# A change to a kernel

A Trainium2 kernel in raw Bass. Each change is traced through the code before it is run; then its result is given, and at the end why.

## The inputs

From the reference program:

~~~python
kernel_name = 'mk_adj_preln_d2_adj_r2_764b65'
~~~

The reference program's inputs, by name, type and shape:

~~~text
x: float32 [16, 512, 256]
adj: float32 [16, 512, 512]
L0_gnn_W1: float32 [512, 256]
L0_gnn_b1: float32 [512]
L0_gnn_gamma: float32 [512]
L0_gnn_beta: float32 [512]
L0_gnn_W2: float32 [256, 512]
L0_gnn_b2: float32 [256]
L1_gnn_Wv: float32 [256, 256]
L1_gnn_bv: float32 [256]
L1_gnn_aw: float32 [512, 1]
L1_gnn_ab: float32 [1]
L1_gnn_Wk: float32 [3, 256, 256]
L1_gnn_bk: float32 [3, 256]
~~~

## The kernel

This version passes the check below. Parts that the changes do not touch are left out, as marked.

~~~python
from contextlib import ExitStack
import math
import concourse.bass as bass
from concourse import mybir
P = 128
F32 = mybir.dt.float32
F32R = mybir.dt.float32r
I32 = mybir.dt.int32
ALU = mybir.AluOpType
ACT = mybir.ActivationFunctionType
FIRST_WAIT = 13
EPS_LN = 1e-5
EPS_ROW = 1e-12
SLOPE = 0.2
MID = (1.0 + SLOPE) / 2
ARM = (1.0 - SLOPE) / 2
class Step:
    def __init__(self, k4, par, k=None, batches=None):
        self.k4 = k4
        self.par = par
        self.k = k
        have = (lambda d: True) if k is None else (lambda d: 0 <= k + d < batches)
        self.here, self.prev, self.prev2, self.next, self.next2 = (have(d) for d in (0, -1, -2, 1, 2))
def at(s, ahead, tile=3):
    return s.k4 + (4 * ahead + tile + 1)
# ... lines 26 to 29 left out
def wait(eng, sem, value):
    if not isinstance(value, int) or value > 0:
        eng.wait_ge(sem, value)
def run_steps(eng, batches, body, setup=None):
    last = batches - 2
# ... lines 35 to 45 left out
def build(nc, x, adj, adj_t, w1_t, b1, gamma, beta, w2_t, b2, wv_t, bv, aw, ab, wk, bk, out):
    NB, C, D = x.shape
    HID = w1_t.shape[1]
    TI = C // P
    TD = D // P
# ... lines 51 to 54 left out
    with ExitStack() as ctx:
        def sb(name, shape, dt):
            return ctx.enter_context(nc.sbuf_tensor(name, [P] + shape, dt))
        def sem(name):
            return ctx.enter_context(nc.semaphore(name))
        ps0 = ctx.enter_context(nc.psum_tensor("ps0", [P, 4, 512], F32))
        ps1 = ctx.enter_context(nc.psum_tensor("ps1", [P, 4, 512], F32))
# ... lines 62 to 64 left out
        inc = sb("inc", [2, TI, C], F32R)
# ... lines 66 to 71 left out
        part_a = sb("part_a", [4, 512], F32R)
# ... lines 73 to 82 left out
        p_lo = sb("p_lo", [TI, D], F32R)
# ... lines 84 to 86 left out
        e_sb = sb("e_sb", [TI, C], F32)
        hw = sb("hw", [C], F32)
        a_hi = sb("a_hi", [TI, C], F32R)
        a_lo = sb("a_lo", [TI, C], F32R)
# ... lines 91 to 109 left out
        sj = sb("sj", [TI], F32)
# ... lines 111 to 113 left out
        si = sb("si", [TI], F32)
# ... lines 115 to 120 left out
        ident = sb("ident", [P], F32)
# ... lines 122 to 154 left out
        pe_m, pe_u, pe_z, pe_nt, pe_y, pe_g, pe_o = (
            sem(n) for n in ("pe_m", "pe_u", "pe_z", "pe_nt", "pe_y", "pe_g", "pe_o"))
        pe_xt, pe_y2, pe_si, pe_y10, pe_p, pe_v = (
# ... lines 158 to 160 left out
        ac_xl, ac_v, ac_xt, ac_y2, ac_abs, ac_er, ac_exp, ac_a, ac_y10, ac_p = (
            sem(n) for n in ("ac_xl", "ac_v", "ac_xt", "ac_y2", "ac_abs", "ac_er", "ac_exp", "ac_a", "ac_y10", "ac_p"))
        po_xb, h_hi_made, h_lo_made, po_skip, po_out, po_y0, po_plo, po_glo = (
            sem(n) for n in ("po_xb", "h_hi_made", "h_lo_made", "po_skip", "po_out", "po_y0",
                             "po_plo", "po_glo"))
        dv_inc, dv_inct, dv_hw, dv_a, dv_alo = (sem(n) for n in ("dv_inc", "dv_inct", "dv_hw", "dv_a", "dv_alo"))
        dv_bec, dv_be, dv_mlo, dv_ulo, dv_dn, dv_z, dv_ntlo, dv_ylo, dv_g, dv_x1 = (
# ... lines 168 to 172 left out
        dv_ahi, dv_vx = sem("dv_ahi"), sem("dv_vx")
        dv_dnt = [sem(f"dv_dnt{i}") for i in range(4)]
        dv_xtlo, dv_y2lo, dv_si, dv_sj, dv_ric, dv_ri, dv_p, dv_v, dv_glo, dv_out = (
            sem(n) for n in ("dv_xtlo", "dv_y2lo", "dv_si", "dv_sj", "dv_ric", "dv_ri", "dv_p", "dv_v",
                             "dv_glo",
                             "dv_out"))
        def f32(ap):
            return ap.bitcast(F32)
# ... lines 181 to 185 left out
        def glo(s, ahead, tile=3):
# ... lines 187 to 195 left out
        def _(sp):
# ... lines 197 to 199 left out
            def load_w_row(s, ahead):
                row = adj_first[bass.ds(s.k4 + 4 * ahead, 1)].broadcast_to([P, C])
                sp.dma_start(w_row[:, :], row).then_inc(ld_wr, 16)
# ... lines 203 to 211 left out
            sp.dma_start(w1_f, w1_t.rearrange("(c p) n -> p c n", p=P)).then_inc(ld_w1, 16)
            sp.dma_start(b2_row[:, :], rows(b2, D)).then_inc(ld_b2, 16)
            sp.dma_start(w2_f, w2_t.rearrange("(c p) n -> p c n", p=P)).then_inc(ld_w2, 16)
# ... lines 215 to 233 left out
            def step(s):
# ... lines 235 to 256 left out
                if s.next and s.k != 0:
                    wait(sp, dv_inc, at(s, 1, 1))
                    load_adj(s, 1, 1)
                    wait(sp, dv_a, at(s, -1))
# ... lines 261 to 267 left out
            sp.wait_ge(st_out, 16 * (NB - 1 + TI))
        @block.gpsimd
        def _(pool):
# ... lines 271 to 276 left out
            pool.memset(ident[:, :], 0.0).then_inc(su_pool, 1)
            pool.wait_ge(su_pool, 2)
            pool.affine_select(out=ident[:, :], in_=ident[:, :], compare_op=ALU.not_equal, fill=1.0, base=0,
                               pattern=[[-1, P]], channel_multiplier=1).then_inc(su_pool, 1)
            pool.memset(f32(y2_hi[:, :, D:D2]), 1.0).then_inc(su_pool, 1)
            def rs_of_pair(s, lo_t):
                hi_t = lo_t + 2
                wait(pool, dv_mvx, at(s, 1, hi_t - 1))
                pool.tensor_scalar(v_x[:, lo_t:hi_t], mv_x[:, lo_t:hi_t, 1], EPS_LN, 1.0, ALU.add,
                                   ALU.mult).then_inc(po_vx, 2)
# ... lines 287 to 289 left out
            def rs_of_x(s):
                lo_t, hi_t = (0 if s.next else TI), (2 * TI if s.prev else TI)
                wait(pool, dv_mvx, at(s, 1))
                pool.tensor_scalar(v_x[:, lo_t:hi_t], mv_x[:, lo_t:hi_t, 1], EPS_LN, 1.0, ALU.add,
                                   ALU.mult).then_inc(po_vx, 4)
# ... lines 295 to 297 left out
            def h_hi_of(s, t):
                pool.tensor_scalar(h_hi[:, t, 0:D], h_f[:, t, :], 1.0, 0.0, ALU.mult,
                                   ALU.add).then_inc(h_hi_made, 1)
            def h_lo_of(s, t):
                wait(pool, h_hi_made, at(s, 1, t))
                pool.tensor_tensor(h_lo[:, t, :], h_f[:, t, :], f32(h_hi[:, t, 0:D]),
                                   ALU.subtract).then_inc(h_lo_made, 1)
            def skip_of(s, t):
                o = 1 - s.par
                wait(pool, ac_hf, at(s, 1, t))
# ... lines 308 to 315 stand in the diff
                if s.next:
                    wait(pool, pe_m, at(s, 0))
                    for t in range(TI):
                        skip_of(s, t)
                        h_hi_of(s, t)
                        h_lo_of(s, t)
            def step(s):
# ... lines 323 to 332 left out
                if s.next and s.k != -1:
                    wait(pool, ld_x, dma_at(s, 0))
                    wait(pool, dv_x1, at(s, -1))
                    for c in range(TI):
                        pool.tensor_tensor(skip[:, o, c, :], xin[:, c, :], b2_row[:, :], ALU.add).then_inc(po_xb, 1)
                if s.k not in (-1, 0):
                    h_parts(s)
                if s.prev2 and s.prev:
                    for t in range(TI - 1):
                        wait(pool, ac_v, at(s, -2, t))
                        pool.tensor_tensor(x1[:, q, t, :], y10[:, t, D:], x1[:, q, t, :], ALU.add).then_inc(po_out, 1)
                if s.here:
                    wait(pool, dv_mvr, at(s, 0))
                    pool.tensor_scalar(v_r[:, :], mv_r[:, :, 1], EPS_LN, 1.0, ALU.add, ALU.mult).then_inc(po_vr, 4)
                    wait(pool, po_vr, at(s, 0))
                    pool.tensor_tensor(rs_r[:, :], v_r[:, :], minus_half[:, 0:TI], ALU.pow).then_inc(po_rsr, 4)
                if s.prev2 and s.prev:
                    for t in range(TI - 1, TI):
                        wait(pool, ac_v, at(s, -2, t))
                        pool.tensor_tensor(x1[:, q, t, :], y10[:, t, D:], x1[:, q, t, :], ALU.add).then_inc(po_out, 1)
# ... lines 353 to 359 left out
                if s.prev and s.here:
                    wait(pool, dv_alo, at(s, -1))
                    y0_of(s)
                if s.here and s.next:
                    for t in range(TI):
                        wait(pool, ac_g, at(s, 0, t))
                        pool.tensor_tensor(g_lo[:, t, :], g_f[:, t, :], f32(g_hi[:, t, :]),
                                           ALU.subtract).then_inc(po_glo, 1)
                if s.k == 0:
                    pool.wait_ge(dv_inct, 2 * TI)
                    for t in range(TI):
                        skip_of(s, t)
                    pool.wait_ge(su_wkhi, 1)
                    wait(pool, dv_x1, at(s, 0))
# ... lines 374 to 386 stand in the diff
                        pool.wait_ge(dv_vx, h + 1)
                        pool.tensor_tensor(rs_x[:, pair], v_x[:, pair], minus_half[:, pair],
                                           ALU.pow).then_inc(po_rsx, 2)
            def setup():
                pool.wait_ge(dv_inct, TI)
                pool.wait_ge(ld_b2, 16)
                for c in range(TI):
                    pool.wait_ge(ld_x0[c // 2], 16)
                    pool.tensor_tensor(skip[:, 0, c, :], xin[:, c, :], b2_row[:, :], ALU.add).then_inc(po_xb, 1)
                for c in range(TI):
                    pool.wait_ge(po_xb, c + 1)
                    pool.wait_ge(ac_hf, c + 1)
                    pool.tensor_tensor(skip[:, 0, c, :], skip[:, 0, c, :], h_f[:, c, :],
                                       ALU.add).then_inc(po_skip, 1)
# ... lines 401 to 404 left out
                pool.tensor_tensor(bk_row[:, :], bk_f[:, 0, :], bk_f[:, 1, :], ALU.add).then_inc(su_rows, 1)
                pool.wait_ge(su_rows, 2)
                pool.tensor_tensor(bk_row[:, :], bk_row[:, :], bk_f[:, 2, :], ALU.add).then_inc(su_rows, 1)
# ... lines 408 to 410 left out
        def _(act):
# ... lines 412 to 426 left out
            def step(s):
                q, o = s.par, 1 - s.par
                if s.here:
                    for d in range(TD):
                        wait(act, pe_u, at(s, 0, 2 * d + 1))
                        act.activation(part_a[:, d, :], ps0[:, d, :], ACT.Copy).then_inc(ac_u, 2)
# ... lines 433 to 446 left out
                def xt_of(t):
                    if s.prev:
                        wait(act, pe_xt, at(s, -1, 2 * t + 1))
                        act.activation(xt_hi[:, t * 512:(t + 1) * 512], ps0[:, t, :], ACT.Copy).then_inc(ac_xt, 2)
# ... lines 451 to 460 left out
                def relu_v(t):
                    if s.prev2 and s.prev:
                        wait(act, dv_v, at(s, -2, t))
                        act.activation(y10[:, t, D:], y10[:, t, D:], ACT.Relu).then_inc(ac_v, 1)
                def y2_of(t):
                    if s.prev:
                        wait(act, pe_y2, at(s, -1, t))
                        act.activation(y2_hi[:, t, 0:D], ps0[:, (t + 2) % 4, 0:D], ACT.Copy).then_inc(ac_y2, 1)
# ... lines 469 to 480 left out
                else:
                    act.wait_ge(su_w2, 1)
                    act.activation(w2_hi[:, :, :], w2_c[:, :, :], ACT.Copy).then_inc(su_w2hi, 1)
# ... lines 484 to 487 left out
                if s.k == 0:
                    act.wait_ge(su_pe, 1)
                    act.activation(c_e[:, :], ps1[:, 2, 0:1], ACT.Identity, bias=ab_c[:, :]).then_inc(su_c, 1)
                    act.activation(c0_row[:, :], ps1[:, 0, 0:D], ACT.Copy).then_inc(su_c, 1)
                    act.activation(wk_f[:, :, D:D2], ps1[:, 1, 0:2 * TD].rearrange("p (a b) -> p a b", a=TD),
                                   ACT.Copy).then_inc(su_wk, 1)
                    act.wait_ge(su_c, 1)
                    act.activation(c_e[:, :], ps1[:, 2, 1:2], ACT.Identity, bias=c_e[:, :]).then_inc(su_c, 1)
# ... lines 496 to 505 left out
                def spread(t):
                    if s.prev:
                        if t == 0:
                            wait(act, pe_si, at(s, -1))
                            wait(act, dv_sj, at(s, -1))
                            wait(act, dv_alo, at(s, -2))
                        bank = (t + 2) % 4
                        act.activation(e_sb[:, t, :], ps1[:, 0, :], ACT.Abs, bias=sj[:, bank:bank + 1]).then_inc(ac_abs, 1)
                def exp(t):
                    if s.prev:
                        wait(act, ac_abs, at(s, -1, t))
                        bank = (t + 2) % 4
                        act.activation(e_sb[:, t, :], e_sb[:, t, :], ACT.Exp, bias=sj_mid[:, bank:bank + 1],
                                       scale=ARM).then_inc(ac_exp, 1)
                def eps_of_rows():
                    if s.prev:
                        for h in range(2):
                            act.activation(er[:, 2 * h:2 * h + 2], si[:, 2 - 2 * h:4 - 2 * h], ACT.Exp,
                                           bias=ln_eps[:, :], scale=-MID).then_inc(ac_er, 2)
                def y10_out(t):
                    if s.prev:
                        wait(act, po_out, at(s, -2, t))
                        if t == 0:
                            wait(act, po_plo, at(s, -2))
                        wait(act, pe_y10, at(s, -1, t))
                        act.activation(y10[:, t, :], ps1[:, (t + 1) % 4, :], ACT.Copy).then_inc(ac_y10, 1)
                def nt_hi(t):
                    if s.here:
                        wait(act, pe_nt, at(s, 0, t))
                        act.activation(part_a[:, t, :], ps0[:, t, :], ACT.Copy).then_inc(ac_nt, 1)
                def hi_of_a(t):
                    if s.prev:
                        wait(act, dv_a, at(s, -1, t))
                        act.activation(a_hi[:, t, :], e_sb[:, t, :], ACT.Copy).then_inc(ac_a, 1)
                if s.prev and not s.here:
                    spread(0)
                    spread(1)
                    exp(0)
                    spread(2)
# ... lines 545 to 554 stand in the diff
                    for t in range(TI):
                        wait(act, dv_p, at(s, -1, t))
                        act.activation(p_hi[:, t, :], y10[:, t, 0:D], ACT.Copy).then_inc(ac_p, 1)
                    return
                def y_hi(t):
                    if s.here:
# ... lines 561 to 563 left out
                        act.activation(part_a[:, t, 0:D], ps1[:, (t + 1) % 4, 0:D], ACT.Copy,
# ... lines 565 to 571 left out
                def p_hi_of():
                    if s.prev:
                        for t in range(TI):
                            wait(act, dv_p, at(s, -1, t))
                            act.activation(p_hi[:, t, :], y10[:, t, 0:D], ACT.Copy).then_inc(ac_p, 1)
                def g_hi_of():
                    if s.here:
                        for t in range(TI):
                            wait(act, dv_g, at(s, 0, t))
                            act.activation(g_hi[:, t, :], g_f[:, t, :], ACT.Copy).then_inc(ac_g, 1)
# ... lines 582 to 598 left out
                if s.k == 0:
# ... lines 600 to 607 left out
                    act.activation(wk_hi[:, :, :], wk_f, ACT.Copy).then_inc(su_wkhi, 1)
                    return
                y_hi(0)
                hi_of_a(1)
                y_hi(1)
                hi_of_a(2)
# ... lines 614 to 616 left out
                hi_of_a(3)
                if s.k == -1:
                    m_hi()
                    act.wait_ge(ld_w1, 16)
                    for d in range(TD):
                        act.activation(w1_hi[:, d, :], w1_f[:, d, :], ACT.Copy).then_inc(su_w1hi, 1)
                elif s.next:
                    m_hi()
# ... lines 625 to 632 stand in the diff
            def mm(dst, stationary, moving, first, last):
                return pe.matmul(dst, stationary, moving, start=first, stop=last, skip_group_check=True)
            def col(t):
                return slice(t * P, (t + 1) * P)
            pe.wait_ge(su_pool, 3)
            for _ in range(FIRST_WAIT):
                mm(ps1[:, 3, 0:P], ident[:, :], ident[:, :], True, True)
            pe.wait_ge(su_ones, 3)
            def mean_of_beta():
                pe.wait_ge(su_gb, 2)
                for c in range(TH):
                    mm(ps1[:, 0, 0:D], beta_f[:, c, :], w2_f[:, c, :], c == 0, c == TH - 1)
# ... lines 645 to 659 left out
            def step(s):
                q, o = s.par, 1 - s.par
                if s.here:
                    if s.k != 0:
                        wait(pe, dv_inct, at(s, 0))
                    for d in range(TD):
                        if s.prev2:
                            wait(pe, dv_p, at(s, -2, d))
                        for e in range(TI):
# ... lines 669 to 672 left out
                            mm(ps0[:, d, :], part_b[:, e, d * P:(d + 1) * P], inct[:, q, e, :], e == 0, False)
                            last = mm(ps0[:, d, :], part_b[:, e, D + d * P:D + (d + 1) * P], inct[:, q, e, :],
                                      False, e == TI - 1)
                        last.then_inc(pe_u, 2)
                def v_tile(s, t, ps):
                    if s.prev2:
                        for j in range(TI):
                            if t == 0:
                                wait(pe, po_plo, at(s, -2, j))
                            mm(ps[:, t, 0:D], a_hi[:, j, col(t)], p_hi[:, j, :], j == 0, False)
                            mm(ps[:, t, 0:D], a_hi[:, j, col(t)], p_lo[:, j, :], False, False)
# ... lines 684 to 693 stand in the diff
                    return mm(ps0[:, t, 0:D2], a_lo[:, j, col(t)], y2_hi[:, j, :], False, j == TI - 1)
                if s.prev2 and s.here:
                    wait(pe, dv_x1, at(s, -1))
# ... lines 697 to 719 stand in the diff
                            mean_of_gamma()
                        for d in range(TD):
                            if t == 0:
                                wait(pe, dv_ulo, at(s, 0, 2 * d + 1))
                            if t == 0 and d == 0 and s.prev2:
                                wait(pe, dv_p, at(s, -2))
                            if s.k == 0 and t == 0:
                                pe.wait_ge(su_w1lo, d + 1)
                            u_hi, u_lo = part_a[:, d, col(t)], part_a[:, TD + d, col(t)]
                            mm(ps0[:, t, :], u_hi, w1_hi[:, d, :], d == 0, False)
                            mm(ps0[:, t, :], u_hi, w1_lo[:, d, :], False, False)
                            last = mm(ps0[:, t, :], u_lo, w1_hi[:, d, :], False, d == TD - 1)
# ... lines 732 to 735 left out
                if s.prev:
                    if s.here:
                        wait(pe, ac_xl, at(s, -1))
                    for t in range(2):
                        if s.here:
                            wait(pe, dv_z, at(s, 0, t))
                        else:
                            wait(pe, dv_v, at(s, -2, t))
                            wait(pe, ac_xl, at(s, -1, 2 * t + 1))
                        for j in range(2):
                            for d in range(TD):
                                last = pe.transpose(ps0[:, t, col(2 * j + d)], xl[:, 2 * t + j, col(d)],
                                                    ident[:, :])
                        last.then_inc(pe_xt, 2)
# ... lines 750 to 755 stand in the diff
                    for t in range(TI):
                        bank = (t + 2) % 4
                        if s.here and t < 2:
                            wait(pe, dv_z, at(s, 0, bank))
                        wait(pe, dv_xtlo, at(s, -1, t | 1))
                        for d in range(TD):
                            xt = slice((2 * t + d) * P, (2 * t + d + 1) * P)
                            mm(ps0[:, bank, 0:D2], xt_hi[:, xt], wk_hi[:, d, 0:D2], d == 0, False)
# ... lines 764 to 790 stand in the diff
                        wait(pe, dv_y2lo, at(s, -1))
                        wait(pe, dv_sj, at(s, -1))
                    for t in range(TI):
                        wait(pe, ac_relu, at(s, 0, t))
                        for c in range(TH):
                            last = pe.transpose(ps0[:, t, col(c)], r_sb[:, t, col(c)], ident[:, :])
                        last.then_inc(pe_nt, 1)
                y10_tile(2)
                y10_tile(3)
                if s.here:
# ... lines 801 to 803 left out
                    for t in range(TI):
                        wait(pe, dv_ntlo, at(s, 0, t))
                        if s.prev:
                            wait(pe, ac_y10, at(s, -1, t))
                        bank = (t + 1) % 4
# ... lines 809 to 824 left out
                def m_stage():
                    wait(pe, dv_inc, at(s, 1))
                    wait(pe, h_lo_made, at(s, 1))
                    for t in range(TI):
                        for i in range(TI):
                            mm(ps0[:, t, 0:D2], inc[:, o, i, col(t)], h_hi[:, i, :], i == 0, False)
                            last = mm(ps0[:, t, 0:D], inc[:, o, i, col(t)], h_lo[:, i, :], False, i == TI - 1)
                        last.then_inc(pe_m, 1)
                def g_stage():
                    for t in range(TI):
                        for i in range(TI):
                            if t == 0:
                                wait(pe, dv_ylo, at(s, 0, i))
                            mm(ps1[:, (t + 1) % 4, 0:D], inc[:, q, i, col(t)], part_a[:, i, 0:D], i == 0, False)
# ... lines 839 to 844 stand in the diff
                        if s.next:
                            wait(pe, dv_mlo, at(s, 1, t))
                        else:
                            wait(pe, dv_ntlo, at(s, 0, t))
                        for j in range(TI):
                            if t == 0:
                                wait(pe, ac_a, at(s, -1, j))
                            mm(ps0[:, t, 0:D2], a_hi[:, j, col(t)], y2_hi[:, j, :], j == 0, False)
                            mm(ps0[:, t, 0:D], a_hi[:, j, col(t)], y2_lo[:, j, :], False, False)
                        for j in range(TI):
                            if t == 0:
                                wait(pe, dv_alo, at(s, -1, j))
                            last = mm(ps0[:, t, 0:D2], a_lo[:, j, col(t)], y2_hi[:, j, :], False, j == TI - 1)
                        last.then_inc(pe_p, 1)
# ... lines 859 to 869 stand in the diff
                                wait(pe, ac_a, at(s, -1, j))
                                wait(pe, dv_alo, at(s, -1, j))
                            last = p_part(t, j)
                        last.then_inc(pe_p, 1)
                if s.k == -1:
                    m_first()
                elif s.k == 0:
                    g_stage()
                    m_stage()
                elif s.next:
                    m_stage()
# ... lines 881 to 891 stand in the diff
                    for t in range(TI):
                        for e in range(TI):
                            if t == 0:
                                wait(pe, *glo(s, 0, e))
                            mm(ps1[:, (t + 1) % 4, 0:D], inct[:, q, e, col(t)], g_hi[:, e, :], e == 0, False)
                            last = mm(ps1[:, (t + 1) % 4, 0:D], inct[:, q, e, col(t)], g_lo[:, e, :], False,
                                      e == TI - 1)
                        last.then_inc(pe_o, 1)
            run_steps(pe, NB, step)
        @block.vector
        def _(dve):
            def step(s):
                q, o = s.par, 1 - s.par
                def stats_x(t, ahead):
                    if s.next2 if ahead == 2 else s.next:
                        if s.k == -1:
                            dve.wait_ge(ld_x0[t // 2], 16)
                        elif t == 0:
                            wait(dve, ld_x, dma_at(s, ahead - 1))
                        dve.bn_stats(st_x[:, t, :], xin[:, t, :]).then_inc(dv_stx, 1)
                def sums(t, s=s):
                    if s.next:
# ... lines 914 to 917 left out
                        dve.scalar_tensor_tensor(hw[:, :], f32(inc[:, 1 - s.par, t, :]), 1.0, w_row[:, :], ALU.mult,
                                                 ALU.mult, accum_out=dn_t[:, 0, t:t + 1]).then_inc(dv_hw, 1)
                def adj_of(t):
                    return adj_late[:, t % 2, :] if s.k == -1 and t >= 2 else adj_sb[:, t % 2, :]
                def incidence(t):
                    if s.next:
                        if s.k == -1:
                            dve.wait_ge(ld_a0[t], 16)
                        elif t % 2 == 0:
                            wait(dve, ld_a, half_at(s, 0, t // 2))
                        if t == 0:
                            wait(dve, pe_g, at(s, -1))
                        dve.tensor_scalar(inc[:, o, t], adj_of(t), 0.0, None,
                                          ALU.not_equal).then_inc(dv_inc, 1)
                def u_lo(d, s=s):
                    if s.here:
                        wait(dve, ac_u, at(s, 0, 2 * d + 1))
                        dve.tensor_tensor(part_a[:, TD + d, :], ps0[:, d, :], f32(part_a[:, d, :]),
                                          ALU.subtract).then_inc(dv_ulo, 2)
                def v_tile(t):
                    if s.prev2 and (s.here or not s.prev or t > 1):
# ... lines 939 to 945 stand in the diff
                                                 ALU.mult, ALU.add).then_inc(dv_v, 1)
                        if not s.prev:
                            dve.wait_ge(dv_v, at(s, -2, t))
                            dve.scalar_tensor_tensor(x1[:, q, t, :], y10[:, t, D:], 0.0, x1[:, q, t, :],
                                                     ALU.max, ALU.add).then_inc(dv_out, 1)
                def lo_of_xt(t):
                    if s.prev:
                        wait(dve, ac_xt, at(s, -1, 2 * t + 1))
                        dve.tensor_tensor(xt_lo[:, t * 512:(t + 1) * 512], ps0[:, t, :],
                                          f32(xt_hi[:, t * 512:(t + 1) * 512]), ALU.subtract).then_inc(dv_xtlo, 2)
# ... lines 956 to 961 left out
                def shift_of_x(lo_t, hi_t):
                    wait(dve, po_rsx, at(s, 1, hi_t - 1))
                    dve.scalar_tensor_tensor(nb_x[:, lo_t:hi_t], mv_x[:, lo_t:hi_t, 0], -1.0, rs_x[:, lo_t:hi_t],
                                             ALU.mult, ALU.mult).then_inc(dv_nbx, hi_t - lo_t)
                def norm_x():
# ... lines 967 to 978 left out
                    dve.scalar_tensor_tensor(nb_x[:, lo_t:hi_t], mv_x[:, lo_t:hi_t, 0], -1.0, rs_x[:, lo_t:hi_t],
                                             ALU.mult, ALU.mult).then_inc(dv_nbx, 4)
# ... lines 981 to 993 left out
                def safe_total():
                    dve.wait_ge(dv_dnt[0], at(s, 0))
                    dve.scalar_tensor_tensor(safe, total, 0.0, neg, ALU.max, ALU.add).then_inc(dv_dnt[1], 4)
# ... lines 997 to 999 left out
                def dn_of_total():
                    dve.wait_ge(dv_dnt[2], at(s, 0))
                    dve.tensor_tensor(dn[:, :], inv, pos, ALU.mult).then_inc(dv_dn, 4)
                def z_tile(t):
                    if s.here:
# ... lines 1005 to 1008 left out
                        dve.scalar_tensor_tensor(r_sb[:, t, :], ps0[:, t, :], dn[:, t:t + 1], b1_row[:, :],
                                                 ALU.mult, ALU.add).then_inc(dv_z, 1)
# ... lines 1011 to 1014 left out
                def lo_of_y2(t):
                    if s.prev:
                        wait(dve, ac_y2, at(s, -1, t))
                        dve.tensor_tensor(y2_lo[:, t, :], ps0[:, (t + 2) % 4, 0:D], f32(y2_hi[:, t, 0:D]),
                                          ALU.subtract).then_inc(dv_y2lo, 1)
                def lo_of_nt(t):
                    if s.here:
                        wait(dve, ac_nt, at(s, 0, t))
                        dve.tensor_tensor(part_b[:, t, :], ps0[:, t, :], f32(part_a[:, t, :]),
                                          ALU.subtract).then_inc(dv_ntlo, 1)
                def mult_a(t):
                    if s.prev:
                        wait(dve, ac_exp, at(s, -1, t))
                        dve.tensor_tensor(e_sb[:, t, :], e_sb[:, t, :], adjt_sb[:, o, t, :],
                                          ALU.mult).then_inc(dv_a, 1)
                def lo_of_a(t):
                    if s.prev:
                        wait(dve, ac_a, at(s, -1, t))
                        dve.tensor_tensor(a_lo[:, t, :], e_sb[:, t, :], f32(a_hi[:, t, :]),
                                          ALU.subtract).then_inc(dv_alo, 1)
                def y_lo(t):
                    if s.here:
# ... lines 1037 to 1039 left out
                        dve.scalar_tensor_tensor(part_a[:, t, D:], ps1[:, (t + 1) % 4, 0:D], rs_r[:, t:t + 1],
                                                 f32(part_a[:, t, 0:D]), ALU.mult,
                                                 ALU.subtract).then_inc(dv_ylo, 1)
# ... lines 1043 to 1049 left out
                def m_lo(t):
                    if s.next:
                        wait(dve, ac_m, at(s, 1, t))
                        dve.scalar_tensor_tensor(part_b[:, t, D:], ps0[:, t, 0:D], be[:, o, t:t + 1],
                                                 f32(part_b[:, t, 0:D]), ALU.mult, ALU.subtract).then_inc(dv_mlo, 1)
# ... lines 1055 to 1063 left out
                def row_sums(tiles, made):
                    dve.wait_ge(ac_er, at(s, -1))
                    dve.tensor_tensor(ri_t[:, tiles], ps0[:, tiles, D], er[:, tiles], ALU.add).then_inc(dv_ric, made)
                def p_tile(t):
                    dve.scalar_tensor_tensor(y10[:, t, 0:D], ps0[:, t, 0:D], ri[:, o, t:t + 1], y10[:, t, 0:D],
                                             ALU.mult, ALU.add).then_inc(dv_p, 1)
                def p_out():
                    wait(dve, pe_p, at(s, -1))
                    row_sums(slice(0, TI), 4)
                    dve.wait_ge(dv_ric, at(s, -1))
                    dve.reciprocal(ri[:, o, :], ri_t[:, :]).then_inc(dv_ri, 4)
                    wait(dve, ac_y10, at(s, -1))
                    dve.wait_ge(dv_ri, at(s, -1))
                    for t in range(TI):
                        p_tile(t)
                def g_out():
                    wait(dve, pe_xt, at(s, -1))
                    for t in range(TI):
                        wait(dve, pe_g, at(s, 0, t))
                        dve.scalar_tensor_tensor(g_f[:, t, :], ps1[:, (t + 1) % 4, 0:D], be[:, q, t:t + 1],
                                                 c0_row[:, :], ALU.mult, ALU.add).then_inc(dv_g, 1)
# ... lines 1085 to 1097 left out
                def x1_tile(t):
# ... lines 1099 to 1102 left out
                    dve.scalar_tensor_tensor(x1[:, q, t, :], ps1[:, (t + 1) % 4, 0:D], dn[:, t:t + 1],
                                             skip[:, q, t, :], ALU.mult, ALU.add).then_inc(dv_x1, 1)
                def stats_x1(t):
                    dve.wait_ge(dv_x1, at(s, 0, t))
# ... lines 1107 to 1117 left out
                def first_loads():
                    def h_lo_of(t):
                        wait(dve, ac_hf, at(s, 1, t))
                        wait(dve, h_hi_made, at(s, 1, t))
                        dve.tensor_tensor(h_lo[:, t, :], h_f[:, t, :], f32(h_hi[:, t, 0:D]),
                                          ALU.subtract).then_inc(h_lo_made, 1)
# ... lines 1124 to 1158 left out
                def w1_lo_of(d):
                    dve.wait_ge(su_w1hi, d + 1)
                    dve.tensor_tensor(w1_lo[:, d, :], w1_f[:, d, :], f32(w1_hi[:, d, :]),
                                      ALU.subtract).then_inc(su_w1lo, 1)
                def first_step():
# ... lines 1164 to 1179 left out
                    for c in range(TH):
                        last = dve.scalar_tensor_tensor(w2_c[:, c, :], w2_f[:, c, :], gam_c[:, c:c + 1],
# ... lines 1182 to 1188 left out
                    dve.tensor_tensor(w2_lo[:, :, :], w2_c[:, :, :], f32(w2_hi[:, :, :]), ALU.subtract).then_inc(su_w2lo, 1)
# ... lines 1190 to 1233 left out
                if s.next or s.here:
                    chain = norm_x()
                elif s.prev:
                    for h in range(2):
                        pair = slice(TI + 2 * h, TI + 2 * h + 2)
# ... lines 1239 to 1246 stand in the diff
                    next(chain, None)
                    incidence(1)
                    next(chain, None)
                    if s.here:
                        sign_of_total()
# ... lines 1252 to 1291 left out
                z_tile(3)
                stats_r(2)
                lo_of_xt(0)
                stats_r(3)
                if s.here:
# ... lines 1297 to 1321 stand in the diff
                if s.here:
                    sums(1)
                    mult_a(0)
                    lo_of_nt(0)
                    mult_a(1)
                    lo_of_nt(1)
                    lo_of_nt(2)
                    mult_a(2)
# ... lines 1330 to 1332 left out
                    lo_of_a(0)
                    mult_a(3)
                    y_lo(0)
                    lo_of_a(1)
                    y_lo(1)
                    lo_of_a(2)
                    y_lo(2)
                    y_lo(3)
                    lo_of_a(3)
                elif s.prev:
                    last_scores()
                sums(2)
                stats_x(0, 2)
                sums(3)
                m_parts()
# ... lines 1348 to 1354 stand in the diff
                        wait(dve, ac_y10, at(s, -1, t))
                        wait(dve, pe_p, at(s, -1, t))
                        row_sums(slice(t, t + 1), 1)
                        dve.wait_ge(dv_ric, at(s, -1, t))
                        dve.reciprocal(ri[:, o, t:t + 1], ri_t[:, t:t + 1]).then_inc(dv_ri, 1)
# ... lines 1360 to 1364 left out
                    stats_x(t, 2)
                if s.next:
                    p_out()
                if s.here and not s.next:
                    for t in range(TI):
# ... lines 1370 to 1377 stand in the diff
def kernel(x, adj, L0_gnn_W1, L0_gnn_b1, L0_gnn_gamma, L0_gnn_beta, L0_gnn_W2, L0_gnn_b2,
           L1_gnn_Wv, L1_gnn_bv, L1_gnn_aw, L1_gnn_ab, L1_gnn_Wk, L1_gnn_bk):
    import numpy as np
    import concourse.bacc as bacc
    from concourse.bass_utils import run_bass_kernel_spmd
    def columns(v):
        return np.asarray(v).reshape(-1, P).T
    adj = np.asarray(adj)
    data = {
# ... lines 1387 to 1390 left out
        "aw": np.asarray(L1_gnn_aw).reshape(2, -1, P).transpose(2, 1, 0), "ab": L1_gnn_ab,
# ... lines 1392 to 1403 left out
~~~

## The check

Each version is built for the chip and then run in the instruction-level simulator with its race detector on. The run must end, and the outputs must be finite and agree with the reference within bounds. A version can fail by a data race, a semaphore race, a deadlock, NaN or inf, wrong values, a read of memory that it has not written, or a refusal by the build. The simulator fills memory that was never written with NaN and refuses most reads of bytes that still belong to an earlier tile.

## Change 1, to the kernel above

~~~diff
--- before.py
+++ after.py
@@ -308,8 +308,8 @@
                 wait(pool, po_xb, at(s, 1, t))
                 pool.tensor_tensor(skip[:, o, t, :], skip[:, o, t, :], h_f[:, t, :],
                                    ALU.add).then_inc(po_skip, 1)
-            def y0_of(s):
-                for t in range(TI):
+            def y0_of(s, tiles=range(TI)):
+                for t in tiles:
                     wait(pool, ac_y10, at(s, -1, t))
                     pool.tensor_tensor(y10[:, t, D:], y10[:, t, D:], bk_row[:, :], ALU.add).then_inc(po_y0, 1)
             def h_parts(s):
@@ -374,13 +374,15 @@
                     for d in range(TD):
                         pool.tensor_tensor(wk_lo[:, d, :], wk_f[:, d, :], f32(wk_hi[:, d, :]),
                                            ALU.subtract).then_inc(su_wklo, 1)
+                if s.prev and not s.here:
+                    y0_of(s, range(2))
                 if s.prev:
                     for t in range(TI):
                         wait(pool, ac_p, at(s, -1, t))
                         pool.tensor_tensor(p_lo[:, t, :], y10[:, t, 0:D], f32(p_hi[:, t, :]),
                                            ALU.subtract).then_inc(po_plo, 1)
                 if s.prev and not s.here:
-                    y0_of(s)
+                    y0_of(s, range(2, TI))
                 if s.here and not s.next:
                     for h in range(2):
                         pair = slice(TI + 2 * h, TI + 2 * h + 2)
@@ -545,10 +547,11 @@
                     spread(3)
                     exp(1)
                     exp(2)
+                    wait(act, dv_a, at(s, -1, 1))
+                    act.activation(a_hi[:, 1, :], e_sb[:, 1, :], ACT.Copy).then_inc(ac_a, 2)
                     exp(3)
-                    for t in (2, 3):
-                        wait(act, dv_a, at(s, -1, t))
-                        act.activation(a_hi[:, t, :], e_sb[:, t, :], ACT.Copy).then_inc(ac_a, 3 if t == 2 else 1)
+                    hi_of_a(2)
+                    hi_of_a(3)
                     eps_of_rows()
                     for t in range(TI):
                         y10_out(t)
@@ -625,8 +628,8 @@
                     g_hi_of()
                     p_hi_of()
                 else:
+                    g_hi_of()
                     p_hi_of()
-                    g_hi_of()
             run_steps(act, NB, step)
         @block.tensor
         def _(pe):
@@ -684,10 +687,25 @@
                         for j in range(TI):
                             last = mm(ps[:, t, 0:D], a_lo[:, j, col(t)], p_hi[:, j, :], False, j == TI - 1)
                         last.then_inc(pe_v, 1)
-                def v_part(t, j):
+                def v_of_p_hi(t, j):
                     mm(ps1[:, t, 0:D], a_hi[:, j, col(t)], p_hi[:, j, :], j == 0, False)
                     mm(ps1[:, t, 0:D], a_lo[:, j, col(t)], p_hi[:, j, :], False, False)
-                    return mm(ps1[:, t, 0:D], a_hi[:, j, col(t)], p_lo[:, j, :], False, j == TI - 1)
+                def v_last():
+                    wait(pe, ac_y10, at(s, -2))
+                    for j in range(2):
+                        wait(pe, ac_p, at(s, -2, j))
+                        for t in range(TI):
+                            v_of_p_hi(t, j)
+                    for t in range(TI):
+                        for j in range(2, TI):
+                            if t == 0:
+                                wait(pe, ac_p, at(s, -2, j))
+                            v_of_p_hi(t, j)
+                        for j in range(TI):
+                            if t == 0:
+                                wait(pe, po_plo, at(s, -2, j))
+                            last = mm(ps1[:, t, 0:D], a_hi[:, j, col(t)], p_lo[:, j, :], False, j == TI - 1)
+                        last.then_inc(pe_v, 1)
                 def p_part(t, j):
                     mm(ps0[:, t, 0:D2], a_hi[:, j, col(t)], y2_hi[:, j, :], j == 0, False)
                     mm(ps0[:, t, 0:D], a_hi[:, j, col(t)], y2_lo[:, j, :], False, False)
@@ -697,23 +715,13 @@
                     v_tile(s, 0, ps1)
                     v_tile(s, 1, ps1)
                 elif s.prev2 and s.prev:
+                    wait(pe, dv_p, at(s, -2))
+                    v_tile(s, 0, ps0)
                     v_tile(s, 1, ps0)
                     wait(pe, dv_x1, at(s, -1, 1))
                     v_tile(s, 2, ps1)
-                    wait(pe, dv_x1, at(s, -1, 2))
-                    v_tile(s, 3, ps1)
                 elif s.prev2:
-                    wait(pe, ac_y10, at(s, -2))
-                    for j in range(2):
-                        wait(pe, po_plo, at(s, -2, j))
-                        for t in range(TI):
-                            v_part(t, j)
-                    for t in range(TI):
-                        for j in range(2, TI):
-                            if t == 0:
-                                wait(pe, po_plo, at(s, -2, j))
-                            last = v_part(t, j)
-                        last.then_inc(pe_v, 1)
+                    v_last()
                 if s.here:
                     for t in range(TI):
                         if s.k == 0 and t == 2:
@@ -750,6 +758,9 @@
                 if s.here:
                     v_tile(s, 2, ps1)
                     v_tile(s, 3, ps1)
+                elif s.prev2 and s.prev:
+                    wait(pe, dv_x1, at(s, -1, 2))
+                    v_tile(s, 3, ps1)
                 if s.prev:
                     if s.k == 1:
                         pe.wait_ge(su_wklo, TD)
@@ -764,27 +775,38 @@
                             mm(ps0[:, bank, 0:D2], xt_hi[:, xt], wk_lo[:, d, 0:D2], False, False)
                             last = mm(ps0[:, bank, 0:D2], xt_lo[:, xt], wk_hi[:, d, 0:D2], False, d == TD - 1)
                         last.then_inc(pe_y2, 1)
-                def y10_tile(t):
+                def y10_tile(t, parts=range(TD)):
                     if s.prev:
                         if t < 3:
                             wait(pe, dv_v, at(s, -2, t + 1))
-                        else:
+                        elif s.here:
                             wait(pe, ac_abs, at(s, -1))
                         bank = (t + 1) % 4
-                        for d in range(TD):
+                        for d in parts:
                             xt = slice((2 * t + d) * P, (2 * t + d + 1) * P)
                             mm(ps1[:, bank, :], xt_hi[:, xt], wk_hi[:, d, D2:WX], d == 0, False)
                             mm(ps1[:, bank, :], xt_hi[:, xt], wk_lo[:, d, D2:WX], False, False)
                             last = mm(ps1[:, bank, :], xt_lo[:, xt], wk_hi[:, d, D2:WX], False, d == TD - 1)
-                        last.then_inc(pe_y10, 1)
-                y10_tile(0)
-                if s.prev:
+                        if TD - 1 in parts:
+                            last.then_inc(pe_y10, 1)
+                def row_of_si(row):
+                    wait(pe, dv_si, at(s, -1))
+                    for t in range(TI):
+                        column = si[:, (t + 2) % 4:(t + 2) % 4 + 1].broadcast_to([P, P])
+                        last = pe.transpose(row[:, col(t)], column, ident[:, :])
+                    last.then_inc(pe_si, 4)
+                if s.prev and not s.here:
+                    y10_tile(0, range(1))
+                    wait(pe, dv_sj, at(s, -1))
+                    wait(pe, dv_y2lo, at(s, -1, 1))
+                    row_of_si(ps0[:, 3, :])
                     wait(pe, dv_v, at(s, -2, 0))
-                    wait(pe, dv_si, at(s, -1))
-                    for t in range(TI):
-                        column = si[:, (t + 2) % 4:(t + 2) % 4 + 1].broadcast_to([P, P])
-                        last = pe.transpose(ps1[:, 0, col(t)], column, ident[:, :])
-                    last.then_inc(pe_si, 4)
+                    y10_tile(0, range(1, TD))
+                else:
+                    y10_tile(0)
+                    if s.prev:
+                        wait(pe, dv_v, at(s, -2, 0))
+                        row_of_si(ps1[:, 0, :])
                 y10_tile(1)
                 if s.here:
                     if s.prev:
@@ -839,6 +861,21 @@
                             last = mm(ps1[:, (t + 1) % 4, 0:D], inc[:, q, i, col(t)], part_a[:, i, D:], False,
                                       i == TI - 1)
                         last.then_inc(pe_g, 1)
+                def g_last():
+                    def part(t, i):
+                        mm(ps1[:, (t + 1) % 4, 0:D], inc[:, q, i, col(t)], part_a[:, i, 0:D], i == 0, False)
+                        return mm(ps1[:, (t + 1) % 4, 0:D], inc[:, q, i, col(t)], part_a[:, i, D:], False,
+                                  i == TI - 1)
+                    wait(pe, dv_ylo, at(s, 0, 2))
+                    for i in range(3):
+                        for t in range(3):
+                            part(t, i)
+                    wait(pe, dv_ylo, at(s, 0, 3))
+                    for t in range(3):
+                        part(t, 3).then_inc(pe_g, 1)
+                    for i in range(TI):
+                        last = part(3, i)
+                    last.then_inc(pe_g, 1)
                 def p_stage():
                     wait(pe, dv_y2lo, at(s, -1))
                     for t in range(TI):
@@ -859,11 +896,16 @@
                 def p_last():
                     wait(pe, dv_sj, at(s, -1))
                     wait(pe, dv_y2lo, at(s, -1))
-                    for j in range(2):
-                        wait(pe, dv_ahi, j + 1)
-                        wait(pe, dv_alo, at(s, -1, j))
-                        for t in range(TI):
-                            p_part(t, j)
+                    wait(pe, dv_ahi, 1)
+                    wait(pe, dv_alo, at(s, -1, 0))
+                    for t in range(3):
+                        p_part(t, 0)
+                    wait(pe, ac_abs, at(s, -1))
+                    p_part(3, 0)
+                    wait(pe, ac_a, at(s, -1, 1))
+                    wait(pe, dv_alo, at(s, -1, 1))
+                    for t in range(TI):
+                        p_part(t, 1)
                     for t in range(TI):
                         for j in range(2, TI):
                             if t == 0:
@@ -881,11 +923,8 @@
                     g_stage()
                     p_stage()
                 elif s.here:
+                    g_last()
                     p_stage()
-                    g_stage()
-                    ahead = Step(4 * s.k + 4, o, s.k + 1, NB)
-                    wait(pe, dv_p, at(s, -1))
-                    v_tile(ahead, 0, ps0)
                 elif s.prev:
                     p_last()
                 if s.here:
@@ -939,7 +978,9 @@
                         v_out(s, t, ps1)
                 def v_out(s, t, ps):
                     if s.prev2:
-                        if t == 0:
+                        if not s.prev:
+                            wait(dve, po_y0, at(s, -2, t))
+                        elif t == 0:
                             wait(dve, po_y0, at(s, -2))
                         wait(dve, pe_v, at(s, -2, t))
                         dve.scalar_tensor_tensor(y10[:, t, D:], ps[:, t, 0:D], ri[:, s.par, t:t + 1], y10[:, t, D:],
@@ -1239,8 +1280,8 @@
                         dve.wait_ge(po_rsx, at(s, 1, 2 * h + 1))
                         dve.scalar_tensor_tensor(nb_x[:, pair], mv_x[:, pair, 0], -1.0, rs_x[:, pair], ALU.mult,
                                                  ALU.mult).then_inc(dv_nbx, 2)
-                        if h == 0:
-                            v_out(s, 1, ps0)
+                        v_out(s, h, ps0)
+                    v_tile(2)
                 def opening_of_steps():
                     next(chain, None)
                     incidence(0)
@@ -1297,25 +1338,31 @@
                     for _ in norm_r():
                         pass
                 lo_of_xt(1)
-                v_tile(2)
+                if s.here or not s.prev:
+                    v_tile(2)
                 v_tile(3)
-                for t in range(TI):
+                for t in range(TI if s.here else TI - 1):
                     lo_of_y2(t)
                 if s.prev:
+                    if not s.here:
+                        wait(dve, ac_y2, at(s, -1))
                     dve.tensor_copy(si[:, :], ps0[:, :, D + 1]).then_inc(dv_si, 4)
                     dve.tensor_scalar(sj[:, :], ps0[:, :, D], c_e[:, 0:1], None, ALU.add)
                     dve.tensor_scalar(sj_mid[:, :], ps0[:, :, D], c_e[:, 0:1], MID, ALU.add,
                                       ALU.mult).then_inc(dv_sj, 4)
+                    if not s.here:
+                        lo_of_y2(3)
                 def last_scores():
-                    for t in range(2):
-                        mult_a(t)
-                        dve.wait_ge(dv_a, at(s, -1, t))
-                        dve.tensor_scalar(a_hi[:, t, :], e_sb[:, t, :], 1.0, 0.0, ALU.mult,
-                                          ALU.add).then_inc(dv_ahi, 1)
-                        dve.wait_ge(dv_ahi, t + 1)
-                        dve.tensor_tensor(a_lo[:, t, :], e_sb[:, t, :], f32(a_hi[:, t, :]),
-                                          ALU.subtract).then_inc(dv_alo, 1)
+                    mult_a(0)
+                    dve.wait_ge(dv_a, at(s, -1, 0))
+                    dve.tensor_scalar(a_hi[:, 0, :], e_sb[:, 0, :], 1.0, 0.0, ALU.mult,
+                                      ALU.add).then_inc(dv_ahi, 1)
+                    dve.wait_ge(dv_ahi, 1)
+                    dve.tensor_tensor(a_lo[:, 0, :], e_sb[:, 0, :], f32(a_hi[:, 0, :]),
+                                      ALU.subtract).then_inc(dv_alo, 1)
+                    mult_a(1)
                     mult_a(2)
+                    lo_of_a(1)
                     mult_a(3)
                     lo_of_a(2)
                     lo_of_a(3)
@@ -1348,7 +1395,6 @@
                 if s.here and s.next:
                     g_out()
                 elif s.here:
-                    p_out()
                     g_out()
                 elif s.prev:
                     for t in range(TI):
@@ -1370,8 +1416,7 @@
                         wait(dve, ac_g, at(s, 0, t))
                         dve.tensor_tensor(g_lo[:, t, :], g_f[:, t, :], f32(g_hi[:, t, :]),
                                           ALU.subtract).then_inc(dv_glo, 1)
-                    ahead = Step(4 * s.k + 4, o, s.k + 1, NB)
-                    v_out(ahead, 0, ps0)
+                    p_out()
                 if s.here:
                     x1_out()
             run_steps(dve, NB, step)
~~~

### Trace

1. The diff, hunk by hunk.
   - Pool: `y0_of` takes a tile range. The step without `here` splits it into tiles 0-1 before the `p_lo` loop and tiles 2-3 after it (`y10`, `po_y0`).
   - ACT, `s.prev and not s.here`: `a_hi[1]` is made here with `ac_a` += 2, then tiles 2 and 3 through `hi_of_a`.
   - ACT, `here and not next`: `g_hi_of` now precedes `p_hi_of`.
   - PE: `v_part` becomes `v_of_p_hi` plus `v_last` (ps1, `pe_v`). At k = NB, v tile 0 joins tile 1 in ps0 and tile 3 moves after the xt transposes.
   - PE: `y10_tile` takes parts, and its `ac_abs` wait for t = 3 now needs `s.here`. `row_of_si` goes to ps0 bank 3 when not `here`, otherwise to ps1 bank 0.
   - PE: `g_last` is new, `p_last` is reordered with an `ac_abs` wait, and the look-ahead v tile at k = NB-1 is gone.
   - DVE: `v_out` waits, two `v_out` calls in the k = NB opening, `lo_of_y2(3)` after sj, `last_scores`, and `p_out` after `g_lo`.

2. Pool split. `wait(dve, po_y0, at(s, -2, t))` in the final step is per tile, and Pool makes tiles in order 0,1 then 2,3, so counts match tile numbers. `y0_of` touches `y10[:, t, D:]` while `p_lo` reads `y10[:, t, 0:D]`; the columns are disjoint. Each `y0_of` waits `ac_y10`, which precedes it. This closes.

3. ACT `ac_a`. At k = NB the increments are 2 (tile 1), 1, 1, a total of 4. `wait(pe, ac_a, at(s, -1, 1))` asks for base + 2, met exactly by the tile 1 instruction. Tile 0 of `a_hi` comes from DVE with `dv_ahi`, which PE awaits with `wait(pe, dv_ahi, 1)`. `lo_of_a(1)` awaits `ac_a` at tile 1. Counts agree.

4. Step k = NB-1. Does putting `g_last` ahead of `p_stage` deadlock or clash? The y tiles sit in ps1 banks 1,2,3,0 for t = 0..3. `g_last` writes banks 1,2,3 after `dv_ylo` tile 2, when those three have been read, and bank 0 after `dv_ylo` tile 3. Each bank carries one group with `i == 0` as start and `i == TI - 1` as stop, so interleaving across banks is harmless: the Trainium skill's PSUM page ties the clearing of `has_written` to a bank and quadrant. DVE then does `g_out`, `g_lo` (after `ac_g`) and `p_out` (after `pe_p`). ACT does g_hi before p_hi, which matches. PE's output stage needs only glo, which precedes `p_out`. No cycle.

5. k = NB, v tiles. `wait(pe, dv_p, at(s, -2))` guards ps0 after `p_out` read it. Then tiles 0 and 1 go to ps0 banks 0 and 1, and the transposes into banks 0 and 1 wait `dv_v` tile t. DVE runs `v_out(s, h, ps0)` for h = 0, 1 and then `v_tile(2)`, which needs PE's tile 2 in ps1 bank 2 after `dv_x1` tile 1 (that tile's bank is 2). Tile 3 is issued after the transposes, in ps1 bank 3 after `dv_x1` tile 2. DVE reaches `v_tile(3)` after both `lo_of_xt` calls. Everything moves forward.

6. k = NB, the si row. PE issues `y10_tile(0, range(1))` (ps1 bank 1, after `dv_v` tile 1), then waits `dv_sj` and `dv_y2lo` tile 1, then `row_of_si(ps0[:, 3, :])`. The former content of ps0 bank 3 is y2 tile 1, bank (1+2)%4 = 3. Its readers are `y2_of(1)`, `lo_of_y2(1)` and the si/sj reads, all covered by those two waits. DVE's late `lo_of_y2(3)` reads bank (3+2)%4 = 1, not 3. The write of the row is safe.

7. Who reads the row? ACT's `spread` is the consumer, and its line is
   `act.activation(e_sb[:, t, :], ps1[:, 0, :], ACT.Abs, bias=sj[:, bank:bank + 1]).then_inc(ac_abs, 1)`.
   Is it altered by any hunk? The ACT hunk at 545 begins after the `spread` calls, and no hunk touches its definition. So at k = NB, `spread(0)` to `spread(3)` still read ps1 bank 0, while the row lies in ps0 bank 3. The step `if s.prev and not s.here:` calls exactly this function.

8. What does ps1 bank 0 hold at k = NB? The last writer at k = NB-1 is the output stage at t = 3: bank (3+1)%4 = 0, columns 0:D. The next writer is `y10_tile(3)` at k = NB, also bank (3+1)%4 = 0, all 512 columns. The score input is therefore the old x1 product or y10 of tile 3, never the si row.

9. Are `spread` and `y10_tile(3)` ordered? Before the change every `y10_tile(3)` had `wait(pe, ac_abs, at(s, -1))`. Now it is under `elif s.here`, so at k = NB tile 3 has no wait of its own.
   PE order at k = NB: row_of_si (`pe_si` += 4), `dv_v` tile 0, rest of tile 0, tile 1 (waits `dv_v` tile 2), tile 2 (waits `dv_v` tile 3), tile 3. DVE increments `dv_v` tile 3 before it makes sj, so those waits are satisfied before ACT may even begin `spread`.
   In the other direction, ACT's waits are `pe_si`, `dv_sj` and `dv_alo` of the batch before; `pe_si` is raised ahead of tile 3's matmuls and does not cover them. The first `ac_abs` wait on PE is in `p_last`, behind tile 3. Thus neither side waits for the other: PE writes ps1 bank 0 while ACT may read it. The Trainium skill's PSUM page lists a TensorE write with a ScalarE access of one bank and quadrant as a collision needing a semaphore.

10. Could another chain order them by chance? `y10_out(3)` awaits `pe_y10`, but ACT issues it after all four spreads, so it only orders later work. `exp` and `mult_a` follow `ac_abs` and feed `p_last`, again behind tile 3. No printed edge closes it.

11. `p_last`: tiles 0-2 write ps0 banks 0-2, and bank 3 follows `ac_abs`. This protects a row in ps0 bank 3 that nobody reads, which confirms where the intended consumer would be. `v_last` at k = NB+1 awaits `ac_p` per j, which covers `p_hi`, and `po_plo` before `p_lo`; it closes.

12. Weighing. Wrong scores in the last batch follow on any schedule, but they show only when the outputs are compared. The unordered ps1 bank 0 accesses exist in every schedule as missing edges, and the race detector meets them during the run. No deadlock was found, and the stale bank was written earlier, so it is not an unwritten read. The forecast is a data race at step k = NB between `spread` and `y10_tile(3)`, with wrong values behind it.

Verdict before the run: it fails with a data race (chance of passing: 3 in 100).

### Result

The version failed with a data race.

~~~text
PsumBankConflict: PSUM bank conflict (core 0): Activation READ(ps1) and the earlier PE WRITE(ps1) both use PSUM bank 4, partitions 0-31, and nothing orders them: the earlier instruction is PE instruction #5625 and engine Activation is only synchronized with PE instructions through #5606.
Prior Instruction I-4059 :  PE Matmult out=[dt.float32@ps1_set:[[2048, 128], [1, 512]]] in=[dt.float32r@wk_hi_set+1028:[[1540, 128], [1, 512]], dt.float32r@xt_hi_set+896:[[1024, 128], [1, 128]]] start_tensor_calc=False stop_tensor_calc=False tile_size=(128, 128) tile_position=(0, 0) 
Current Instruction I-1487 : ACT Activation wait:S[dv_alo]>=60 out=[dt.float32@e_sb_set:[[2048, 128], [1, 512]]] in=[dt.float32@ps1_set:[[2048, 128], [1, 512]], dt.float32@sj_set+2:[[4, 128], [1, 1]], 1, 0] func=ActivationFunctionType.Abs  update:S[ac_abs]++1
~~~

## Trying a fix

Steps 7 to 9 found it. The matmul at wk_hi+1028 and xt_hi+896, PE #5625, is y10_tile(3) writing ps1 bank 0, which is PSUM bank 4. Activation I-1487 is spread reading that bank, synchronized only through #5606. The repair must point the final spread at ps0 bank 3, where the row now lies.

~~~diff
--- before.py
+++ after.py
@@ -513,5 +513,6 @@
                             wait(act, dv_alo, at(s, -2))
                         bank = (t + 2) % 4
-                        act.activation(e_sb[:, t, :], ps1[:, 0, :], ACT.Abs, bias=sj[:, bank:bank + 1]).then_inc(ac_abs, 1)
+                        row = ps1[:, 0, :] if s.here else ps0[:, 3, :]
+                        act.activation(e_sb[:, t, :], row, ACT.Abs, bias=sj[:, bank:bank + 1]).then_inc(ac_abs, 1)
                 def exp(t):
                     if s.prev:
~~~

The final spread then reads the row that row_of_si wrote, after pe_si, and leaves ps1 bank 0 to y10_tile(3). The next PE write to ps0 bank 3 is p_part(3, 0), which already waits for ac_abs. DVE reads of that bank for si and sj precede dv_sj, and lo_of_y2(3) uses bank 1. No count changes. The remaining risk is a second fault in the rewritten last steps, hidden so far; passing is likely. Chance of passing: 88 in 100.

The patched version passed the check.

By the diff, the score reads and the matmuls of `y10_tile(3)` now use different banks at k = NB, and the pass bears this out; the patched version was not run on a chip. The patch cures the fault: `spread` reads the row that `pe_si` announces, with no new wait and no overlap or part of the change given up. The printed code shows no second reader to mend. The other hunks passed only together, so none is proven alone.

## Why change 1 failed

The rule is the message's: two engines that use one PSUM bank and the same partitions need an order between them. The Trainium skill's PSUM page agrees for a TensorE write and a ScalarE access. Before the change, the row lay in ps1 bank 0 on every step, and tile 3 waited for `ac_abs`. On a chip the fault is real too: a read that collides mostly returns wrong data, and the code reads the wrong bank on any schedule.

The trace in hindsight. The forecast was right, and by the reported cause. Step 7 decided it by finding `spread` unchanged, and step 9 by finding the lost `ac_abs` wait.

Step 7 is false in "begins after the `spread` calls": the printed hunk opens with the unchanged `spread(3)`, and only its altered lines come after. The finding does not depend on it.

Step 12's second fault, wrong scores from the wrong bank, is absent from the patched version, whose `spread` reads ps0 bank 3 at k = NB. That version's pass also supports, for the check, the closings in steps 2 to 6 and 11.

To carry over. When a change moves data to another PSUM bank for some steps, check that every reader of the data moved under the same condition. If it also drops a wait that guarded the old bank, check that nothing still uses that bank without an order.
